# A change to a kernel

A Trainium2 kernel in raw Bass for eight cores. Each change is traced through the code before it is run; then its result is given, and at the end why.

## The inputs

From the reference program:

~~~python
kernel_name = 'mk_dlrm_tower_d1_rec_r8_9b49f5'
~~~

The reference program's inputs, by name, type and shape, before any split over the cores:

~~~text
dense_ctx: float32 [1024, 16]
ids: int32 [1024, 39]
tbl_0: float32 [1250, 16]
tbl_1: float32 [12500, 16]
tbl_2: float32 [1250, 16]
tbl_3: float32 [125000, 16]
tbl_4: float32 [12500, 16]
tbl_5: float32 [1000, 16]
tbl_6: float32 [12500, 16]
tbl_7: float32 [125000, 16]
tbl_8: float32 [1250, 16]
tbl_9: float32 [125000, 16]
tbl_10: float32 [1000, 16]
tbl_11: float32 [12500, 16]
tbl_12: float32 [1000, 16]
tbl_13: float32 [1250, 16]
tbl_14: float32 [125000, 16]
tbl_15: float32 [1250, 16]
tbl_16: float32 [12500, 16]
tbl_17: float32 [1000, 16]
tbl_18: float32 [125000, 16]
tbl_19: float32 [1250, 16]
tbl_20: float32 [1000, 16]
tbl_21: float32 [125000, 16]
tbl_22: float32 [125000, 16]
tbl_23: float32 [1000, 16]
tbl_24: float32 [125000, 16]
tbl_25: float32 [1000, 16]
tbl_26: float32 [12500, 16]
tbl_27: float32 [125000, 16]
tbl_28: float32 [125000, 16]
tbl_29: float32 [1000, 16]
tbl_30: float32 [12500, 16]
tbl_31: float32 [125000, 16]
tbl_32: float32 [1000, 16]
tbl_33: float32 [125000, 16]
tbl_34: float32 [12500, 16]
tbl_35: float32 [125000, 16]
tbl_36: float32 [12500, 16]
tbl_37: float32 [125000, 16]
tbl_38: float32 [1000, 16]
W_top1: float32 [400, 512]
b_top1: float32 [512]
W_top2: float32 [512, 256]
b_top2: float32 [256]
W_top3: float32 [256, 1]
L0_rec_f0: float32 [1521, 128]
L0_rec_f1: float32 [4992, 128]
L0_rec_f2: float32 [4992, 128]
~~~

## The kernel

This version passes the check below.

~~~python
from contextlib import ExitStack
import concourse.bass as bass
from concourse import mybir
ALU = mybir.AluOpType
ACT = mybir.ActivationFunctionType
AX = mybir.AxisListType
F32 = mybir.dt.float32
F32R = mybir.dt.float32r
I32 = mybir.dt.int32
CORES = 8
BATCH = 1024
ROWS = BATCH // CORES
P = 128
F = 39
D = 16
M = 128
CR = P // D
CHUNKS = ROWS // CR
BLOCKS = [[0], [1]] + [[c, c + 1] for c in range(2, CHUNKS - 2, 2)] + [[CHUNKS - 2], [CHUNKS - 1]]
NB = len(BLOCKS)
WIDEST = 2 * P
HID1, HID2 = 512, 256
H1T, H2T = HID1 // P, HID2 // P
SH = 3
L0 = 7
XP = F + 1
KR = SH * XP
COPIES = -(-(KR + SH * (L0 - 1)) // F)
PARTS = ((0, 3), (3, 6), (6, 7))
NP = len(PARTS)
FIELDS_AT_ONCE = {1: 13, 2: 8}
GATHERS = [-(-F // FIELDS_AT_ONCE[len(b)]) for b in BLOCKS]
GATHERS_BEFORE = 15
GATHERS_IN = [4, 3, 5, 5, 5, 5, 0, 0, 0, 0]
assert GATHERS_BEFORE + sum(GATHERS_IN) == sum(GATHERS) and len(GATHERS_IN) == NB
GATHER0 = [sum(GATHERS[:b]) for b in range(NB)]
ONCHIP = 2
IDS_FIRST = GATHER0[ONCHIP]
FG = FIELDS_AT_ONCE[1]
FU = 4
GROUPS = -(-F // FU)
UNITS = [(b, c, g) for b in range(NB) for g in range(GROUPS) for c in BLOCKS[b]]
UNIT0 = [sum(GROUPS * len(x) for x in BLOCKS[:b]) for b in range(NB)]
UR = 5
PR = 8
AR = 2
W1_PIECES = [(0, 8), (8, 16), (16, 24), (24, 32), (32, 36), (36, F)]
HALF = P // 2
HR = CR // 2
WARM_FIRST, WARM_SECOND = 10, 1
W1_BY_POOL = {12: (4, 5)}
LATE_FROM, LATE_AT_ONCE = 5, 3
def fields_of(g):
    return min(FU, F - FU * g)
ALONE = {0: (1, 3, 5, 6, 8), 1: (1, 3, 5, 7, 9), CHUNKS - 2: (3, 5, 7, 8, 9), CHUNKS - 1: (3, 5, 7, 8)}
def on_vector(c, g):
    if g == 0:
        return False
    if c in ALONE:
        return g in ALONE[c]
    return c % 2 == 0
VECTOR = [u for u in UNITS if on_vector(*u[1:])]
VECTOR_OF = {c: [u for u in VECTOR if u[1] == c] for c in range(CHUNKS)}
SUMMED = [c for c in range(CHUNKS) if VECTOR_OF[c]]
SEEDS = [u for u in UNITS if u[1] in SUMMED and u[2] == 0]
POOLED = [u for u in UNITS if u not in VECTOR and u not in SEEDS]
POOLED_OF = {c: [u for u in POOLED if u[1] == c] for c in range(CHUNKS)}
BY_POOL = [c for c in range(CHUNKS) if POOLED_OF[c]]
LAST = CHUNKS - 1
MIXED = [c for c in BY_POOL if c in SUMMED]
JOINED = [c for c in MIXED if c < 2]
FOLDED = [c for c in BY_POOL if c not in MIXED or c in JOINED]
BY_VECTOR = [c for c in SUMMED if c not in JOINED]
MERGE_GROUPS = (4,)
MERGED = {(b, c, g): (b, c, g + 1) for b in range(2, NB) for c in BLOCKS[b][1:] for g in MERGE_GROUPS}
SUMMANDS_OF = {c: [u for u in POOLED_OF[c] if u not in MERGED and u != UNITS[-1]] for c in range(CHUNKS)}
ADDED = [u for u in POOLED if u in SUMMANDS_OF[u[1]][1:]]
def weighed(u, fields=None):
    at = VECTOR.index(u)
    return sum(fields_of(v[2]) for v in VECTOR[:at]) + (fields_of(u[2]) if fields is None else fields)
def additions(u):
    mine = SUMMANDS_OF[u[1]]
    return ADDED.index(mine[1] if u == mine[0] else u) + 1
def merges(b):
    return [u for u in MERGED if u[0] == b]
def width(b):
    return P * len(BLOCKS[b])
def row0(b):
    return CR * BLOCKS[b][0]
def gather_rows(b, i):
    at = FIELDS_AT_ONCE[len(BLOCKS[b])]
    return min(at, F - at * i) * CR * len(BLOCKS[b])
PE_TURN, PE_G, PE_L0 = 1, 9.5, (5, 6, 8)
DVE_Z, DVE_M0, DVE_SUMS = (0, 0.5, 1.5), 8, 8.5
POOL_JOIN = 0
ACT_COLS, ACT_M0, ACT_G = 1, 7.5, (9.5, 9.5)
FIRST_TURN, FIRST_ROT, FIRST_M0, FIRST_DIAG = 1, 3, (8, 8), 6
FIRST_SPREAD, FIRST_COLS = 0, 1
FIRST_Z, FIRST_L0 = (3, 3, 4), (6, 7, 8)
W1_AFTER = {2: (3,)}
ACT_DIAG, MERGE_LATER = 6.5, 3
def place(b, tenths):
    return int(tenths * len(BLOCKS[b]) * GROUPS / 10)
def parts_at(b, tenths, first):
    return [t if b == 0 else place(b, t) for t in (first if b == 0 else tenths)]
def cin_tower(nc, a, out):
    with ExitStack() as ctx:
        def sb(name, shape, dt=F32):
            return ctx.enter_context(nc.sbuf_tensor(name, shape, dt))
        def ps(name, shape):
            return ctx.enter_context(nc.psum_tensor(name, shape, F32))
        def sem(name):
            return ctx.enter_context(nc.semaphore(name))
        w0 = sb("w0", [P, L0, M])
        w1_hi = sb("w1_hi", [P, F, M], F32R)
        w1_lo = sb("w1_lo", [P, F, M], F32R)
        w2 = sb("w2", [P, F, M])
        wt1 = sb("wt1", [P, 3, HID1])
        wt1_ctx = sb("wt1_ctx", [D, HID1])
        wt2 = sb("wt2", [P, H1T, HID2])
        wt3 = sb("wt3", [P, H2T])
        bt1 = sb("bt1", [P, H1T])
        bt2 = sb("bt2", [P, H2T])
        ident = sb("ident", [P, P])
        mask = sb("mask", [P, HR])
        warm = sb("warm", [P, 1])
        ids = sb("ids", [P, 2, sum(GATHERS)], I32)
        at_row = sb("at_row", [P, sum(GATHERS)], I32)
        emb = sb("emb", [P, sum(GATHERS), D])
        ctx_t = sb("ctx_t", [D, ROWS])
        row_sel = sb("row_sel", [P, CR])
        field_sel = sb("field_sel", [P, P // CR])
        e_x = sb("e_x", [P, F // FG, P])
        x_wrap = sb("x_wrap", [P, 4 * F])
        x_base = sb("x_base", [P, KR])
        base_sb = sb("base_sb", [P, P])
        x_rot = sb("x_rot", [P, 2, L0 + 1, WIDEST])
        z = sb("z", [P, L0, WIDEST])
        m0_hi = sb("m0_hi", [P, 2, WIDEST], F32R)
        m0_lo = sb("m0_lo", [P, 2, WIDEST], F32R)
        x_cols = sb("x_cols", [P, CHUNKS, F])
        prod = sb("prod", [P, PR, FU, M])
        acc_p = sb("acc_p", [P, AR, FU, M])
        half = sb("half", [P, 2, M])
        acc_v = sb("acc_v", [P, AR, FU, M])
        m1 = sb("m1", [P, CHUNKS, M])
        x_diag = sb("x_diag", [P, CHUNKS, F + 1, HR])
        g2 = sb("g2", [P, F + 1, ROWS])
        sums0 = sb("sums0", [P, ROWS])
        sums2 = sb("sums2", [P, ROWS])
        h1 = sb("h1", [P, H1T, ROWS])
        h2 = sb("h2", [P, H2T, ROWS])
        y = sb("y", [1, ROWS])
        w1_in = g2[:, 0:F]
        w0_swapped = prod[:, 0:2].rearrange("p a f m -> p (a f) m")[:, 0:L0]
        u_ps = ps("u_ps", [P, UR, FU * M])
        m0_ps = ps("m0_ps", [P, 512])
        g_ps = [ps("g_ps_low", [P, 512]), ps("g_ps_high", [P, 512])]
        x_dram = {b: nc.dram_tensor(f"x_block{b}", (COPIES * F, CR * len(BLOCKS[b]), D), F32, kind="Internal").ap()
                  for b in range(ONCHIP, NB)}
        s_ids_first = sem("s_ids_first")
        s_ids = sem("s_ids")
        s_at_row = sem("s_at_row")
        s_ident = sem("s_ident")
        s_warm = sem("s_warm")
        s_sel = sem("s_sel")
        s_e_x = sem("s_e_x")
        s_wrap = sem("s_wrap")
        s_rot = sem("s_rot")
        s_base_sb = sem("s_base_sb")
        s_gather = [sem(f"s_gather{col}") for col in range(sum(GATHERS))]
        s_stored = {b: sem(f"s_stored{b}") for b in range(ONCHIP, NB)}
        s_x = {b: sem(f"s_x{b}") for b in range(ONCHIP, NB)}
        s_x_rest = {b: sem(f"s_x_rest{b}") for b in range(ONCHIP, NB)}
        s_w0_in = sem("s_w0_in")
        s_masks = sem("s_masks")
        s_w1_in = [sem(f"s_w1_in{p}") for p in range(len(W1_PIECES))]
        s_w0 = sem("s_w0")
        s_w1_hi = sem("s_w1_hi")
        s_w1_lo = [sem(f"s_w1_lo{p}") for p in range(len(W1_PIECES))]
        s_mask_field = sem("s_mask_field")
        s_late = sem("s_late")
        s_turned = sem("s_turned")
        s_cols = sem("s_cols")
        s_z = sem("s_z")
        s_l0 = sem("s_l0")
        s_m0_hi = sem("s_m0_hi")
        s_m0_lo = sem("s_m0_lo")
        s_sums0 = sem("s_sums0")
        s_u = sem("s_u")
        s_acc = sem("s_acc")
        s_prod = sem("s_prod")
        s_add = sem("s_add")
        s_merged = sem("s_merged")
        s_half = sem("s_half")
        s_fold = sem("s_fold")
        s_seed = sem("s_seed")
        s_join = sem("s_join")
        s_last = sem("s_last")
        s_sum_half = sem("s_sum_half")
        s_sum = sem("s_sum")
        s_diag = sem("s_diag")
        s_g = sem("s_g")
        s_g2 = sem("s_g2")
        s_l2 = sem("s_l2")
        s_z2 = sem("s_z2")
        s_h1_ps = sem("s_h1_ps")
        s_h1_act = sem("s_h1_act")
        s_h2_act = sem("s_h2_act")
        s_h1 = sem("s_h1")
        s_h2_ps = sem("s_h2_ps")
        s_h2 = sem("s_h2")
        s_y_ps = sem("s_y_ps")
        s_y = sem("s_y")
        s_out = sem("s_out")
        LATE = [*((w2[:, lo:hi], a["w2"][:, lo:hi]) for lo, hi in W1_PIECES),
                (wt1[:], a["wt1"]), (wt1_ctx[:], a["wt1_ctx"]), (wt2[:], a["wt2"]),
                (wt3[:], a["wt3"]), (bt1[:], a["bt1"]), (bt2[:], a["bt2"]), (ctx_t[:], a["ctx"])]
        assert len(LATE) <= LATE_AT_ONCE * (NB - LATE_FROM)
        def load_w1(eng, p):
            lo, hi = W1_PIECES[p]
            half = (lo + hi + 1) // 2
            eng.dma_start(w1_in[:, lo:half], a["w1"][:, lo:half]).then_inc(s_w1_in[p], 16)
            eng.dma_start(w1_in[:, half:hi], a["w1"][:, half:hi]).then_inc(s_w1_in[p], 16)
        def load_w0(eng, dst, src):
            half = L0 // 2
            eng.dma_start(dst[0:KR, 0:half], src[:, 0:half]).then_inc(s_w0_in, 16)
            eng.dma_start(dst[0:KR, half:L0], src[:, half:L0]).then_inc(s_w0_in, 16)
        def h1_bank(m):
            return (u_ps[:, (len(UNITS) - UR + m) % UR] if m else m0_ps)[:, 0:ROWS]
        base_ps = m0_ps[:, 2 * P:3 * P]
        def rotated(k0, k1):
            j, at = (0, k0) if k1 <= 3 else (1, k0 - 3)
            return g_ps[j][:, P * at:P * (at + k1 - k0)].rearrange("p (k n) -> p k n", n=P)
        def wait_m1(eng, c):
            if c in BY_VECTOR:
                eng.wait_ge(s_sum, BY_VECTOR.index(c) + 1)
            else:
                eng.wait_ge(s_fold, FOLDED.index(c) + 1)
        def wait_bank(eng, i):
            u = UNITS[i]
            if on_vector(*u[1:]):
                eng.wait_ge(s_acc, weighed(u))
            elif u in SEEDS:
                eng.wait_ge(s_seed, SEEDS.index(u) + 1)
            else:
                eng.wait_ge(s_prod, POOLED.index(u) + 1)
        block = ctx.enter_context(nc.Block())
        @block.sync
        def _(sp):
            def store_x(b):
                rows, at = CR * len(BLOCKS[b]), FIELDS_AT_ONCE[len(BLOCKS[b])]
                for i in range(GATHERS[b]):
                    n, col = gather_rows(b, i), GATHER0[b] + i
                    sp.wait_ge(s_gather[col], 16)
                    sp.dma_start(bass.AP(x_dram[b].tensor, at * i * rows * D, [[D, n], [F * rows * D, COPIES], [1, D]]),
                                 emb[0:n, col, :].unsqueeze(1).broadcast_to([n, COPIES, D])).then_inc(s_stored[b], 16)
            def load_x(b):
                sp.wait_ge(s_stored[b], 16 * GATHERS[b])
                if b >= ONCHIP + 2:
                    sp.wait_ge(s_z, NP * (b - 1))
                    sp.wait_ge(s_turned, b - 1)
                n, slot = width(b), b % 2
                k1 = PARTS[0][1]
                for k, done in ((range(0, k1), s_x[b]), (None, s_x[b]), (range(k1, L0), s_x_rest[b])):
                    if k is None:
                        sp.dma_start(x_rot[0:KR, slot, L0, 0:n],
                                     bass.AP(x_dram[b].tensor, 0, [[0, SH], [n, XP], [1, n]])).then_inc(done, 16)
                    else:
                        sp.dma_start(x_rot[0:KR, slot, k.start:k.stop, 0:n],
                                     bass.AP(x_dram[b].tensor, SH * n * k.start, [[n, KR], [SH * n, len(k)], [1, n]]))\
                            .then_inc(done, 16)
            sp.dma_start(ids[:, :, 0:IDS_FIRST], a["ids"][:, :, 0:IDS_FIRST]).then_inc(s_ids_first, 16)
            sp.dma_start(ident[:], a["ident"]).then_inc(s_ident, 16)
            sp.dma_start(mask[:], a["mask"]).then_inc(s_masks, 16)
            sp.dma_start(ids[:, :, IDS_FIRST:], a["ids"][:, :, IDS_FIRST:]).then_inc(s_ids, 16)
            store_x(ONCHIP)
            for b in range(ONCHIP, NB):
                load_x(b)
                if b >= LATE_FROM:
                    for dst, src in LATE[LATE_AT_ONCE * (b - LATE_FROM):LATE_AT_ONCE * (b - LATE_FROM + 1)]:
                        sp.dma_start(dst, src).then_inc(s_late, 16)
                if b + 1 < NB:
                    store_x(b + 1)
            sp.wait_ge(s_y, 1)
            sp.dma_start(out, y[:]).then_inc(s_out, 16)
            sp.wait_ge(s_out, 16)
        @block.gpsimd
        def _(pool):
            def gather(b, i):
                n, col = gather_rows(b, i), GATHER0[b] + i
                nc.gpsimd.indirect_dma_start(
                    emb[0:n, col, :], None, a["tables"],
                    bass.IndirectOffsetOnAxis(ap=at_row[0:n, col:col + 1], axis=0)).then_inc(s_gather[col], 16)
            def add(u):
                b, c, g = u
                n, nth = fields_of(g), SUMMANDS_OF[c].index(u)
                place_in = BY_POOL.index(c)
                slot = place_in % AR
                pool.wait_ge(s_prod, POOLED.index(u) + 1)
                for merged in (v for v in MERGED if MERGED[v] == u):
                    pool.wait_ge(s_merged, list(MERGED).index(merged) + 1)
                if nth == 1:
                    if place_in >= AR:
                        old = BY_POOL[place_in - AR]
                        if old in FOLDED:
                            pool.wait_ge(s_half, FOLDED.index(old) + 1)
                        else:
                            pool.wait_ge(s_join, MIXED.index(old) + 1)
                    before = prod[:, POOLED.index(SUMMANDS_OF[c][0]) % PR, 0:n]
                else:
                    pool.wait_ge(s_add, additions(SUMMANDS_OF[c][nth - 1]))
                    before = acc_p[:, slot, 0:n]
                nc.gpsimd.tensor_tensor(acc_p[:, slot, 0:n], before, prod[:, POOLED.index(u) % PR, 0:n], ALU.add)\
                    .then_inc(s_add, 1)
            def fold(c):
                nth, slot = FOLDED.index(c), BY_POOL.index(c) % AR
                pool.wait_ge(s_add, additions(SUMMANDS_OF[c][-1]))
                if c in JOINED:
                    pool.wait_ge(s_acc, weighed(VECTOR_OF[c][-1]))
                    nc.gpsimd.tensor_tensor(acc_p[:, slot], acc_p[:, slot], acc_v[:, SUMMED.index(c) % AR], ALU.add)\
                        .then_inc(s_join, 1)
                    pool.wait_ge(s_join, MIXED.index(c) + 1)
                if nth > 0:
                    pool.wait_ge(s_fold, nth)
                nc.gpsimd.tensor_tensor(half[:], acc_p[:, slot, 0:2], acc_p[:, slot, 2:4], ALU.add).then_inc(s_half, 1)
                pool.wait_ge(s_half, nth + 1)
                nc.gpsimd.tensor_tensor(m1[:, c], half[:, 0], half[:, 1], ALU.add).then_inc(s_fold, 1)
            def w1_low(p):
                lo, hi = W1_PIECES[p]
                pool.wait_ge(s_w1_hi, p + 1)
                nc.gpsimd.tensor_tensor(w1_lo[:, lo:hi], w1_in[:, lo:hi], w1_hi[:, lo:hi].bitcast(F32),
                                        ALU.subtract).then_inc(s_w1_lo[p], 1)
            pool.wait_ge(s_ids_first, 16)
            nc.gpsimd.tensor_tensor(at_row[:, 0:IDS_FIRST], ids[:, 0, 0:IDS_FIRST], ids[:, 1, 0:IDS_FIRST], ALU.add)\
                .then_inc(s_at_row, 1)
            pool.wait_ge(s_at_row, 1)
            todo = [(b, i) for b in range(NB) for i in range(GATHERS[b])]
            for n in range(GATHERS_BEFORE):
                if n == IDS_FIRST:
                    pool.wait_ge(s_ids, 16)
                    nc.gpsimd.tensor_tensor(at_row[:, IDS_FIRST:], ids[:, 0, IDS_FIRST:], ids[:, 1, IDS_FIRST:], ALU.add)\
                        .then_inc(s_at_row, 1)
                    pool.wait_ge(s_at_row, 2)
                gather(*todo.pop(0))
                for p in W1_BY_POOL.get(n, ()):
                    w1_low(p)
            for b in range(NB):
                mine = [u for u in POOLED if u[0] == b]
                for n, u in enumerate(mine):
                    if u in ADDED:
                        add(u)
                    share = GATHERS_IN[b]
                    for _ in range(share * (n + 1) // len(mine) - share * n // len(mine)):
                        gather(*todo.pop(0))
                    if u[1] in FOLDED and u[1] not in JOINED and u == POOLED_OF[u[1]][-1]:
                        fold(u[1])
                    if b > 0 and n == POOL_JOIN:
                        for c in BLOCKS[b - 1]:
                            if c in JOINED:
                                fold(c)
            assert not todo
        @block.scalar
        def _(act):
            def copy(dst, src, **kw):
                return nc.scalar.activation(dst, src, ACT.Copy, **kw)
            def move_cols(b):
                n, c0 = len(BLOCKS[b]), BLOCKS[b][0]
                act.wait_ge(s_turned, b + 1)
                if b < ONCHIP:
                    act.wait_ge(s_wrap, 2 * b + 1)
                copy(x_cols[:, c0:c0 + n, :], m0_ps[:, 0:F * n].rearrange("p (c f) -> p c f", f=F)).then_inc(s_cols, 1)
            def copy_base(b):
                act.wait_ge(s_rot, 3 * b + 1)
                if b > 0:
                    act.wait_ge(s_z, NP * b)
                copy(base_sb[0:KR], base_ps[0:KR]).then_inc(s_base_sb, 1)
            def m0_high(b):
                act.wait_ge(s_l0, b + 1)
                if b >= 2:
                    act.wait_ge(s_u, UNIT0[b - 1])
                copy(m0_hi[:, b % 2, 0:width(b)], m0_ps[:, 0:width(b)]).then_inc(s_m0_hi, 1)
            def move_g(b, j):
                n = len(BLOCKS[b])
                act.wait_ge(s_g, 2 * b + j + 1)
                to = g2[:, :, row0(b):row0(b) + CR * n].rearrange("p f (c j r) -> p c j f r", j=2, r=HR)[:, :, j]
                copy(to, g_ps[j][:, 0:n * (F + 1) * HR].rearrange("p (c f r) -> p c f r", c=n, r=HR))\
                    .then_inc(s_g2, 1)
            def diagonal(b):
                cs = slice(BLOCKS[b][0], BLOCKS[b][-1] + 1)
                act.wait_ge(s_cols, b + 1)
                for r in range(HR):
                    copy(x_diag[:, cs, 0:F, r], x_cols[:, cs, :], scale=mask[:, r:r + 1]).then_inc(s_diag, 1)
            def weigh(u):
                b, c, g = u
                i = UNITS.index(u)
                act.wait_ge(s_cols, b + 1)
                if u in SEEDS:
                    nth = SEEDS.index(u)
                    to, done = acc_v[:, nth % AR], s_seed
                    if nth >= AR:
                        old = SUMMED[nth - AR]
                        if old in JOINED:
                            act.wait_ge(s_join, MIXED.index(old) + 1)
                        else:
                            act.wait_ge(s_sum, BY_VECTOR.index(old) + 1)
                else:
                    nth = POOLED.index(u)
                    to, done = prod[:, nth % PR], s_prod
                    if nth >= PR:
                        if POOLED[nth - PR] in MERGED:
                            act.wait_ge(s_merged, list(MERGED).index(POOLED[nth - PR]) + 1)
                        else:
                            act.wait_ge(s_add, additions(POOLED[nth - PR]))
                act.wait_ge(s_u, i + 1)
                for f in range(fields_of(g)):
                    last = copy(to[:, f], u_ps[:, i % UR, M * f:M * (f + 1)],
                                scale=x_cols[:, c, FU * g + f:FU * g + f + 1])
                last.then_inc(done, 1)
            def w1_high(p):
                lo, hi = W1_PIECES[p]
                act.wait_ge(s_w1_in[p], 32)
                copy(w1_hi[:, lo:hi], w1_in[:, lo:hi]).then_inc(s_w1_hi, 1)
            act.wait_ge(s_warm, 1)
            copy(warm[:], warm[:])
            act.wait_ge(s_ids_first, 16)
            load_w0(act, w0, a["w0"])
            load_w0(act, w0_swapped, a["w0_swapped"])
            load_w1(act, 0)
            for p in range(1, len(W1_PIECES)):
                load_w1(act, p)
            w1_high(0)
            move_cols(0)
            copy_base(0)
            w1_high(1)
            w1_high(2)
            m0_high(0)
            w1_high(3)
            act.wait_ge(s_masks, 16)
            for b in range(NB):
                for n, u in enumerate(x for x in UNITS if x[0] == b):
                    if b + 1 < NB:
                        if n == place(b, ACT_COLS):
                            move_cols(b + 1)
                        if b == 0 and n == FIRST_ROT:
                            copy_base(1)
                        if n == (place(b, ACT_M0) if b > 0 else FIRST_M0[0]):
                            m0_high(b + 1)
                    if n == (FIRST_DIAG if b == 0 else place(b, ACT_DIAG) if b + 1 < NB else 0):
                        diagonal(b)
                    for j in range(2):
                        if 0 < b < NB - 2 and n == place(b, ACT_G[j]):
                            move_g(b - 1, j)
                    if u not in VECTOR:
                        weigh(u)
                    if b == 0 and n == 1:
                        w1_high(4)
                        w1_high(5)
            for b in range(NB - 3, NB):
                for j in range(2 if b < NB - 1 else 1):
                    move_g(b, j)
            act.wait_ge(s_late, 16 * len(LATE))
            for m in range(1, H1T, 2):
                act.wait_ge(s_h1_ps, m + 1)
                nc.scalar.activation(h1[:, m], h1_bank(m), ACT.Relu, bias=bt1[:, m:m + 1]).then_inc(s_h1_act, 1)
            act.wait_ge(s_h2_ps, 2)
            nc.scalar.activation(h2[:, 1], g_ps[0][:, 0:ROWS], ACT.Relu, bias=bt2[:, 1:2]).then_inc(s_h2_act, 1)
        @block.vector
        def _(dve):
            def products(b, p):
                k0, k1 = PARTS[p]
                n, w = KR, width(b)
                if b < ONCHIP:
                    if p < 2:
                        dve.wait_ge(s_rot, 3 * b + p + 2)
                    if p == 0:
                        dve.wait_ge(s_base_sb, b + 1)
                    shifted, base = rotated(k0, k1)[0:n], base_sb[0:n].unsqueeze(1)
                else:
                    if p == 0:
                        dve.wait_ge(s_x[b], 32)
                    if p == 1:
                        dve.wait_ge(s_x_rest[b], 16)
                    shifted, base = x_rot[0:n, b % 2, k0:k1, 0:w], x_rot[0:n, b % 2, L0:L0 + 1, 0:w]
                if b > 0:
                    dve.wait_ge(s_l0, b)
                nc.vector.tensor_tensor(z[0:n, k0:k1, 0:w], shifted, base.broadcast_to([n, k1 - k0, w]), ALU.mult)\
                    .then_inc(s_z, 1)
            def selectors():
                dve.wait_ge(s_ident, 16)
                nc.vector.tensor_reduce(row_sel[:], ident[:].rearrange("p (f r) -> p r f", r=CR), AX.X, ALU.add)\
                    .then_inc(s_sel, 1)
                nc.vector.tensor_reduce(field_sel[:], ident[:].rearrange("p (f r) -> p f r", r=CR), AX.X, ALU.add)\
                    .then_inc(s_sel, 1)
            def spread_rows(b, i):
                n, col = gather_rows(b, i), GATHER0[b] + i
                dve.wait_ge(s_gather[col], 16)
                dve.wait_ge(s_sel, 2)
                if b > 0:
                    dve.wait_ge(s_turned, b)
                nc.vector.tensor_tensor(e_x[0:n, i].rearrange("p (r d) -> p r d", d=D),
                                        emb[0:n, col].unsqueeze(1).broadcast_to([n, CR, D]),
                                        row_sel[0:n].unsqueeze(2).broadcast_to([n, CR, D]), ALU.mult).then_inc(s_e_x, 1)
            def wrap_cols(b):
                dve.wait_ge(s_turned, b + 1)
                if b > 0:
                    dve.wait_ge(s_rot, 3 * b)
                nc.vector.tensor_copy(x_wrap[:].rearrange("p (w f) -> p w f", f=F),
                                      m0_ps[:, 0:F].unsqueeze(1).broadcast_to([P, 4, F])).then_inc(s_wrap, 1)
                dve.wait_ge(s_wrap, 2 * b + 1)
                nc.vector.tensor_copy(x_base[:].rearrange("p (s f) -> p s f", f=XP),
                                      x_wrap[:, 0:XP].unsqueeze(1).broadcast_to([P, SH, XP])).then_inc(s_wrap, 1)
            def m0_low(b):
                w = width(b)
                dve.wait_ge(s_m0_hi, b + 1)
                nc.vector.tensor_tensor(m0_lo[:, b % 2, 0:w], m0_ps[:, 0:w], m0_hi[:, b % 2, 0:w].bitcast(F32),
                                        ALU.subtract).then_inc(s_m0_lo, 1)
            def layer0_sums(b):
                nc.vector.tensor_reduce(sums0[:, row0(b):row0(b) + CR * len(BLOCKS[b])],
                                        m0_ps[:, 0:width(b)].rearrange("p (r d) -> p r d", d=D), AX.X, ALU.add)\
                    .then_inc(s_sums0, 1)
            def weigh(u):
                b, c, g = u
                i, slot = UNITS.index(u), SUMMED.index(c) % AR
                nth = VECTOR_OF[c].index(u)
                dve.wait_ge(s_cols, b + 1)
                if nth == 0:
                    dve.wait_ge(s_seed, SUMMED.index(c) + 1)
                dve.wait_ge(s_u, i + 1)
                for f in range(fields_of(g)):
                    acc = acc_v[:, slot, f]
                    if nth > 0:
                        dve.wait_ge(s_acc, weighed(VECTOR_OF[c][nth - 1], f + 1))
                    nc.vector.scalar_tensor_tensor(acc, u_ps[:, i % UR, M * f:M * (f + 1)],
                                                   x_cols[:, c, FU * g + f:FU * g + f + 1], acc, ALU.mult, ALU.add)\
                        .then_inc(s_acc, 1)
            def merge(u):
                one, other = POOLED.index(u), POOLED.index(MERGED[u])
                dve.wait_ge(s_prod, max(one, other) + 1)
                nc.vector.tensor_tensor(prod[:, other % PR], prod[:, one % PR], prod[:, other % PR], ALU.add)\
                    .then_inc(s_merged, 1)
            def join(c, upto):
                acc = acc_v[:, SUMMED.index(c) % AR]
                dve.wait_ge(s_acc, weighed(VECTOR_OF[c][upto - 1]))
                dve.wait_ge(s_add, additions(SUMMANDS_OF[c][-1]))
                nc.vector.tensor_tensor(acc, acc, acc_p[:, BY_POOL.index(c) % AR], ALU.add).then_inc(s_join, 1)
            def add_last():
                n, acc = fields_of(UNITS[-1][2]), acc_v[:, SUMMED.index(LAST) % AR]
                dve.wait_ge(s_acc, weighed(VECTOR_OF[LAST][-1]))
                dve.wait_ge(s_prod, len(POOLED))
                nc.vector.tensor_tensor(acc[:, 0:n], acc[:, 0:n], prod[:, (len(POOLED) - 1) % PR, 0:n], ALU.add)\
                    .then_inc(s_last, 1)
            def sum_up(c):
                nth, acc = BY_VECTOR.index(c), acc_v[:, SUMMED.index(c) % AR]
                if c in MIXED:
                    dve.wait_ge(s_join, MIXED.index(c) + 1)
                else:
                    dve.wait_ge(s_acc, weighed(VECTOR_OF[c][-1]))
                nc.vector.tensor_tensor(acc[:, 0:2], acc[:, 0:2], acc[:, 2:4], ALU.add).then_inc(s_sum_half, 1)
                dve.wait_ge(s_sum_half, nth + 1)
                nc.vector.tensor_tensor(m1[:, c], acc[:, 0], acc[:, 1], ALU.add).then_inc(s_sum, 1)
            def w1_low(p):
                lo, hi = W1_PIECES[p]
                dve.wait_ge(s_w1_hi, p + 1)
                nc.vector.tensor_tensor(w1_lo[:, lo:hi], w1_in[:, lo:hi], w1_hi[:, lo:hi].bitcast(F32),
                                        ALU.subtract).then_inc(s_w1_lo[p], 1)
            nc.vector.memset(warm[:], 0.0).then_inc(s_warm, 1)
            selectors()
            dve.wait_ge(s_masks, 16)
            nc.vector.tensor_copy(x_diag[:, :, F, :], mask[:].unsqueeze(1).broadcast_to([P, CHUNKS, HR]))\
                .then_inc(s_mask_field, 1)
            spread_rows(0, 0)
            dve.wait_ge(s_w0_in, 64)
            nc.vector.tensor_tensor(w0[0:KR], w0[0:KR], w0_swapped[0:KR], ALU.add).then_inc(s_w0, 1)
            spread_rows(0, 1)
            spread_rows(0, 2)
            wrap_cols(0)
            w1_low(0)
            for p in range(NP):
                products(0, p)
            w1_low(1)
            w1_low(2)
            m0_low(0)
            layer0_sums(0)
            for b in range(NB):
                for n, u in enumerate(x for x in UNITS if x[0] == b):
                    if b == 0 and n == FIRST_SPREAD:
                        for i in range(GATHERS[1]):
                            spread_rows(1, i)
                    if b == 0 and n == FIRST_COLS:
                        wrap_cols(1)
                    if b + 1 < NB:
                        for p in range(NP):
                            if n == parts_at(b, DVE_Z, FIRST_Z)[p]:
                                products(b + 1, p)
                        if n == (place(b, DVE_M0) if b > 0 else FIRST_M0[1]):
                            m0_low(b + 1)
                        if n == place(b, DVE_SUMS):
                            layer0_sums(b + 1)
                    for merged in merges(b):
                        if n == UNITS.index(MERGED[merged]) - UNIT0[b] + MERGE_LATER:
                            merge(merged)
                    if b == NB - 1 and n == 0:
                        for c in BLOCKS[b - 1]:
                            join(c, len(VECTOR_OF[c]))
                            sum_up(c)
                    for p in W1_AFTER.get(n, ()) if b == 0 else ():
                        w1_low(p)
                    if u in VECTOR:
                        weigh(u)
                        if u[1] in BY_VECTOR and u[1] not in MIXED and u == VECTOR_OF[u[1]][-1]:
                            sum_up(u[1])
            add_last()
            dve.wait_ge(s_last, 1)
            join(LAST, len(VECTOR_OF[LAST]))
            sum_up(LAST)
            dve.wait_ge(s_g, 2 * NB)
            nc.vector.tensor_copy(g2[:, :, row0(NB - 1) + HR:row0(NB - 1) + CR],
                                  g_ps[1][:, 0:(F + 1) * HR].rearrange("p (f r) -> p f r", r=HR)).then_inc(s_g2, 1)
            dve.wait_ge(s_l2, 1)
            nc.vector.tensor_copy(sums2[:], g_ps[0][:, 0:ROWS]).then_inc(s_z2, 1)
            dve.wait_ge(s_late, 16 * len(LATE))
            for m in range(0, H1T, 2):
                dve.wait_ge(s_h1_ps, m + 1)
                nc.vector.tensor_scalar(h1[:, m], h1_bank(m), bt1[:, m:m + 1], 0.0, ALU.add, ALU.max).then_inc(s_h1, 1)
            dve.wait_ge(s_h2_ps, 1)
            nc.vector.tensor_scalar(h2[:, 0], g_ps[1][:, 0:ROWS], bt2[:, 0:1], 0.0, ALU.add, ALU.max).then_inc(s_h2, 1)
            dve.wait_ge(s_y_ps, 1)
            nc.vector.tensor_copy(y[:], m0_ps[0:1, 0:ROWS]).then_inc(s_y, 1)
        @block.tensor
        def _(pe):
            def place_cols(b, i):
                n = gather_rows(b, i)
                pe.wait_ge(s_e_x, GATHER0[b] + i + 1)
                if b > 0 and i == 0:
                    pe.wait_ge(s_sums0, b)
                last = nc.tensor.matmul(m0_ps[:, FG * i:FG * (i + 1)], e_x[0:n, i], field_sel[0:n, 0:FG],
                                        start=True, stop=True)
                if i == GATHERS[b] - 1:
                    last.then_inc(s_turned, 1)
            def rotate_x(b):
                pe.wait_ge(s_wrap, 2 * b + 2)
                pe.wait_ge(s_cols, b + 1)
                if b > 0:
                    pe.wait_ge(s_z, NP * b)
                nc.tensor.transpose(base_ps[0:KR], x_base[:], ident[:]).then_inc(s_rot, 1)
                for k in range(L0):
                    last = nc.tensor.transpose(rotated(k, k + 1)[0:KR, 0], x_wrap[:, SH * k:SH * k + KR], ident[:])
                    if k in (2, L0 - 1):
                        last.then_inc(s_rot, 1)
            def turn_x(b):
                pe.wait_ge(s_x[b], 32)
                if b > 0:
                    pe.wait_ge(s_sums0, b)
                for k in range(len(BLOCKS[b])):
                    last = nc.tensor.transpose(m0_ps[:, F * k:F * (k + 1)],
                                               x_rot[0:F, b % 2, L0, P * k:P * (k + 1)], ident[0:F, 0:F])
                last.then_inc(s_turned, 1)
            def layer0(b, p):
                w = width(b)
                if p == 0:
                    pe.wait_ge(s_cols, b + 1)
                    pe.wait_ge(s_w0, 1)
                pe.wait_ge(s_z, NP * b + p + 1)
                for k in range(*PARTS[p]):
                    last = nc.tensor.matmul(m0_ps[:, 0:w], w0[0:KR, k], z[0:KR, k, 0:w],
                                            start=(k == 0), stop=(k == L0 - 1))
                if p == NP - 1:
                    last.then_inc(s_l0, 1)
            def inner_products(i):
                b, c, g = UNITS[i]
                if i == UNIT0[b]:
                    pe.wait_ge(s_m0_hi, b + 1)
                lo, hi = FU * g, FU * g + fields_of(g)
                if b == 0:
                    piece = next(p for p, (f0, f1) in enumerate(W1_PIECES) if hi <= f1)
                    pe.wait_ge(s_w1_lo[piece], 1)
                if i >= UR:
                    wait_bank(pe, i - UR)
                cols = slice(P * BLOCKS[b].index(c), P * (BLOCKS[b].index(c) + 1))
                m_hi, m_lo = m0_hi[:, b % 2, cols], m0_lo[:, b % 2, cols]
                w_hi = w1_hi[:, lo:hi].rearrange("p f m -> p (f m)")
                w_lo = w1_lo[:, lo:hi].rearrange("p f m -> p (f m)")
                bank = u_ps[:, i % UR, 0:(hi - lo) * M]
                nc.tensor.matmul(bank, m_hi, w_hi, start=True, stop=False)
                nc.tensor.matmul(bank, m_hi, w_lo, start=False, stop=False)
                if i == UNIT0[b]:
                    pe.wait_ge(s_m0_lo, b + 1)
                nc.tensor.matmul(bank, m_lo, w_hi, start=False, stop=True).then_inc(s_u, 1)
            def layer2_sums(b):
                pe.wait_ge(s_diag, HR * (b + 1))
                if b == 0:
                    pe.wait_ge(s_mask_field, 1)
                else:
                    pe.wait_ge(s_g2, 2 * b)
                for c in BLOCKS[b]:
                    wait_m1(pe, c)
                n = (F + 1) * HR
                for k, c in enumerate(BLOCKS[b]):
                    for j in range(2):
                        on = slice(HALF * j, HALF * (j + 1))
                        last = nc.tensor.matmul(g_ps[j][:, n * k:n * (k + 1)], m1[on, c],
                                                x_diag[on, c].rearrange("p f r -> p (f r)"), start=True, stop=True)
                        if c == BLOCKS[b][-1]:
                            last.then_inc(s_g, 1)
            def layer2():
                pe.wait_ge(s_g2, 2 * NB)
                pe.wait_ge(s_late, 16 * len(LATE))
                for f in range(F):
                    last = nc.tensor.matmul(g_ps[0][:, 0:ROWS], w2[:, f], g2[:, f], start=(f == 0), stop=(f == F - 1))
                last.then_inc(s_l2, 1)
            def hidden1(m, k, values, w):
                last = nc.tensor.matmul(h1_bank(m), w[:, P * m:P * (m + 1)], values, start=(k == 0), stop=(k == 3))
                if k == 3:
                    last.then_inc(s_h1_ps, 1)
            def hidden2():
                for k in range(H1T):
                    if k % 2 == 0:
                        pe.wait_ge(s_h1, k // 2 + 1)
                    else:
                        pe.wait_ge(s_h1_act, k // 2 + 1)
                    for m in range(H2T):
                        last = nc.tensor.matmul(g_ps[1 - m][:, 0:ROWS], wt2[:, k, P * m:P * (m + 1)], h1[:, k],
                                                start=(k == 0), stop=(k == H1T - 1))
                        if k == H1T - 1:
                            last.then_inc(s_h2_ps, 1)
            def output():
                for k, half_done in enumerate((s_h2, s_h2_act)):
                    pe.wait_ge(half_done, 1)
                    last = nc.tensor.matmul(m0_ps[0:1, 0:ROWS], wt3[:, k:k + 1], h2[:, k],
                                            start=(k == 0), stop=(k == H2T - 1))
                last.then_inc(s_y_ps, 1)
            def keep_warm(n, bank, numbers):
                for _ in range(n):
                    nc.tensor.matmul(bank, ident[:], numbers, start=True, stop=True)
            pe.wait_ge(s_ident, 16)
            keep_warm(WARM_FIRST, u_ps[:, UR - 1, 0:P], ident[:])
            for i in range(GATHERS[0]):
                place_cols(0, i)
            rotate_x(0)
            for p in range(NP):
                layer0(0, p)
            keep_warm(WARM_SECOND, u_ps[:, UR - 1, 0:P], ident[:])
            for b in range(NB):
                for n in range(GROUPS * len(BLOCKS[b])):
                    if b + 1 < NB:
                        if b > 0 and n == place(b, PE_TURN):
                            turn_x(b + 1)
                        if b == 0 and n == FIRST_TURN:
                            for i in range(GATHERS[1]):
                                place_cols(1, i)
                        if b == 0 and n == FIRST_ROT:
                            rotate_x(1)
                        for p in range(NP):
                            if n == parts_at(b, PE_L0, FIRST_L0)[p]:
                                layer0(b + 1, p)
                    if 0 < b < NB - 2 and n == place(b, PE_G):
                        layer2_sums(b - 1)
                    inner_products(UNIT0[b] + n)
            layer2_sums(NB - 3)
            pe.wait_ge(s_late, 16 * len(LATE))
            pe.wait_ge(s_sums0, NB)
            for m in range(H1T):
                if m > 0:
                    wait_bank(pe, len(UNITS) - UR + m)
                hidden1(m, 0, sums0[:], wt1[:, 0])
            layer2_sums(NB - 2)
            for m in range(H1T):
                hidden1(m, 1, ctx_t[:], wt1_ctx)
            layer2_sums(NB - 1)
            layer2()
            for m in range(H1T):
                hidden1(m, 2, g2[:, F], wt1[:, 1])
            pe.wait_ge(s_z2, 1)
            for m in range(H1T):
                hidden1(m, 3, sums2[:], wt1[:, 2])
            hidden2()
            output()
def kernel(**inputs):
    import numpy as np
    import concourse.bacc as bacc
    from concourse.bass_utils import run_bass_kernel_spmd
    x = {k: np.asarray(v) for k, v in inputs.items()}
    tables = [x[f"tbl_{f}"] for f in range(F)]
    first_row = np.cumsum([0] + [len(t) for t in tables[:-1]]).astype(np.int32)
    fields = np.zeros((P, sum(GATHERS)), np.int64)
    rows = np.zeros((P, sum(GATHERS)), np.int64)
    for b in range(NB):
        n, at = CR * len(BLOCKS[b]), FIELDS_AT_ONCE[len(BLOCKS[b])]
        for i in range(GATHERS[b]):
            p = np.arange(gather_rows(b, i))
            fields[p, GATHER0[b] + i] = at * i + p // n
            rows[p, GATHER0[b] + i] = row0(b) + p % n
    f0 = x["L0_rec_f0"].reshape(F, F, M)
    field = np.arange(F)
    w0 = np.zeros((KR, L0, M), f0.dtype)
    w0_swapped = np.zeros((KR, L0, M), f0.dtype)
    for k in range(L0):
        for s in range(SH):
            other, on = (field + s + SH * k) % F, XP * s + field
            if s + SH * k <= F // 2:
                w0[on, k] = f0[field, other]
            if 0 < s + SH * k <= F // 2:
                w0_swapped[on, k] = f0[other, field]
    p = np.arange(P)
    shared = {
        "tables": np.concatenate(tables, axis=0),
        "w0": w0, "w0_swapped": w0_swapped,
        "w1": x["L0_rec_f1"].reshape(F, M, M).transpose(1, 0, 2),
        "w2": x["L0_rec_f2"].reshape(F, M, M).transpose(1, 0, 2),
        "wt1": x["W_top1"][:3 * M].reshape(3, M, HID1).transpose(1, 0, 2),
        "wt1_ctx": x["W_top1"][3 * M:],
        "wt2": x["W_top2"].reshape(H1T, P, HID2).transpose(1, 0, 2),
        "wt3": x["W_top3"].reshape(H2T, P).T,
        "bt1": x["b_top1"].reshape(H1T, P).T,
        "bt2": x["b_top2"].reshape(H2T, P).T,
        "ident": np.eye(P, dtype=np.float32),
        "mask": (p[:, None] // D % HR == np.arange(HR)[None, :]).astype(np.float32),
    }
    shared = {k: np.ascontiguousarray(v) for k, v in shared.items()}
    per_core = []
    for core in range(CORES):
        mine = slice(ROWS * core, ROWS * (core + 1))
        own = {"ids": np.stack([x["ids"][mine][rows, fields], first_row[fields]], axis=1),
               "ctx": np.ascontiguousarray(x["dense_ctx"][mine].T)}
        per_core.append({f"in_{k}": v for k, v in {**shared, **own}.items()})
    nc = bacc.Bacc("TRN2", target_bir_lowering=False, num_devices=CORES)
    args = {k[3:]: nc.dram_tensor(k, v.shape, mybir.dt.from_np(v.dtype), kind="ExternalInput").ap()
            for k, v in per_core[0].items()}
    out = nc.dram_tensor("out", (ROWS, 1), F32, kind="ExternalOutput").ap()
    cin_tower(nc, args, out.rearrange("r o -> o r"))
    r = run_bass_kernel_spmd(nc, per_core, core_ids=list(range(CORES)))
    return np.concatenate([r.results[core]["out"] for core in range(CORES)], axis=0)
~~~

## The check

Each version is built for the chip and then run in the instruction-level simulator with its race detector on. The run must end, and the outputs must be finite and agree with the reference within bounds. A version can fail by a data race, a semaphore race, a deadlock, NaN or inf, wrong values, a read of memory that it has not written, or a refusal by the build. The simulator fills memory that was never written with NaN and refuses most reads of bytes that still belong to an earlier tile. The race detector takes semaphore waits and drains, with what follows from them, as order. Queue order serves between TensorE's matmuls and transposes, except in the row-tile case below; on another engine it does not order a compute instruction's write after an earlier compute instruction's read, whatever the distance. It also counts as data races, when nothing orders them, two engines on one PSUM bank and 32-partition quadrant, reads included; two matmuls from different row tiles of one tiling mode into one bank and quadrant; and two Pool instructions in which different Q7 cores both read or both write the same 16 partitions, the cores being counted from each operand's start partition. A wait on an engine's compute instruction covers its earlier compute instructions. Most reads of SBUF or PSUM bytes last written under another tensor's name are refused, padding included.

## Change 1, to the kernel above

~~~diff
--- before.py
+++ after.py
@@ -45,6 +45,7 @@
 PR = 8
 AR = 2
 W1_PIECES = [(0, 8), (8, 16), (16, 24), (24, 32), (32, 36), (36, F)]
+W1_FROM_SP = 4
 HALF = P // 2
 HR = CR // 2
 WARM_FIRST, WARM_SECOND = 10, 1
@@ -274,6 +275,11 @@
             sp.dma_start(ident[:], a["ident"]).then_inc(s_ident, 16)
             sp.dma_start(mask[:], a["mask"]).then_inc(s_masks, 16)
             sp.dma_start(ids[:, :, IDS_FIRST:], a["ids"][:, :, IDS_FIRST:]).then_inc(s_ids, 16)
+            sp.wait_ge(s_w0_in, 64)
+            for p in range(1, W1_FROM_SP):
+                if p > 1:
+                    sp.wait_ge(s_w1_in[p - 2], 32)
+                load_w1(sp, p)
             store_x(ONCHIP)
             for b in range(ONCHIP, NB):
                 load_x(b)
@@ -426,13 +432,14 @@
             act.wait_ge(s_ids_first, 16)
             load_w0(act, w0, a["w0"])
             load_w0(act, w0_swapped, a["w0_swapped"])
+            act.wait_ge(s_w0_in, 32)
             load_w1(act, 0)
-            for p in range(1, len(W1_PIECES)):
-                load_w1(act, p)
             w1_high(0)
             move_cols(0)
             copy_base(0)
             w1_high(1)
+            for p in range(W1_FROM_SP, len(W1_PIECES)):
+                load_w1(act, p)
             w1_high(2)
             m0_high(0)
             w1_high(3)
~~~

### Trace

1. Hunks.
 - `W1_FROM_SP = 4`: a constant, splitting `W1_PIECES` into 1..3 and 4..5.
 - SP: `sp.wait_ge(s_w0_in, 64)`, then `load_w1(sp, p)` for p = 1, 2, 3, with waits on `s_w1_in[0]` and `s_w1_in[1]`, ahead of `store_x(ONCHIP)`. It writes `w1_in`, which is `g2[:, 0:F]`.
 - ACT: new `act.wait_ge(s_w0_in, 32)` before `load_w1(act, 0)`; the loop over pieces 1..5 is gone.
 - ACT: pieces 4 and 5 are loaded after `w1_high(1)`.

2. SP loads, by hand. p=1: fields 8..16, half = (8+16+1)//2 = 12, so DMAs of 8..12 and 12..16, each +16 on `s_w1_in[1]`. p=2: first `s_w1_in[0]` at 32, then 16..20 and 20..24. p=3: `s_w1_in[1]` at 32, then 24..28 and 28..32. ACT covers 0..8, then 32..34, 34..36, 36..38, 38..39. All 39 fields are written once, under `g2`. Each `s_w1_in[p]` gets two increments of 16, total 32, and every wait on it asks for 32. Both increments are needed there.

3. Could SP and ACT block each other? SP waits for 64 on `s_w0_in`; the four w0 DMAs are issued by ACT before its own new wait, and depend only on `s_ids_first`, which SP issued earlier. `w1_high(0)` needs piece 0, issued by ACT just above it. `w1_high(1)` needs piece 1 from SP, which needs only 64 on `s_w0_in`. SP's p=2 needs piece 0 and p=3 needs piece 1, both already in motion. `w1_high(2)` and `w1_high(3)` then follow. No cycle among these.

4. Do pieces 4 and 5 come late enough to stall Pool? Pool's `w1_low(4)` at n=12 waits `s_w1_hi` ≥ 5, and ACT reaches `w1_high(4)` in block 0 at n=1, after issuing both loads. What precedes it on ACT is `move_cols(0)`, `copy_base(0)`, `m0_high(0)`, and the first `weigh` calls, fed by gathers 0..2, which Pool issued long before n=12. `store_x(ONCHIP)` is merely later; its data sit in `emb` columns of their own. This closes.

5. Is the reuse of `g2` still ordered behind SP's writes? ACT waits 32 on every `s_w1_in[p]` before `w1_high`, and its `move_g` comes later on ACT. The `w1_low` readers raise `s_w1_lo[p]`, which PE awaits in block 0 before later `s_g` increments. `move_g` waits for `s_g`. Moving the issuer from ACT to SP leaves that chain intact.

6. Now `act.wait_ge(s_w0_in, 32)`. `load_w0` is called twice ahead of it, each with two `.then_inc(s_w0_in, 16)`: `w0[0:KR, 0:3]`, `w0[0:KR, 3:7]`, `w0_swapped[0:KR, 0:3]`, `w0_swapped[0:KR, 3:7]`. Nothing waits between the four issues, so all four are in flight and the total is 64. Which increments make 32?

7. The threshold is half the total. The first two DMAs may supply it, or the third and fourth, or parts of several. Does queue order fix the answer? The Trainium skill's DMA page says completion is not FIFO per issuing engine, and that two DMAs in flight sharing one semaphore can fill each other's count, with only the full amount telling that all landed. So 32 can be met by different sets of increments, on any schedule in which ACT reaches this line with four in flight.

8. Does anything downstream rest on the value? What follows is `load_w1(act, 0)` into `g2`, disjoint from `w0` and from `prod`, so no data is misread; DVE's reader waits 64. The ambiguity is in the wait itself, and the check lists that as a failure separate from data races. Elsewhere the code's DMA waits ask for a full total: `s_x[b]` 32 of 32, `s_stored[b]` 16·GATHERS[b], `s_late` all of them, with `s_ids_first` and `s_ids` kept apart.

9. Weighing: the SP and ACT reshuffle holds on data, order and progress. The one fault is the half-count wait on `s_w0_in`, met early on ACT, before any output exists. The forecast is a semaphore race there; the remaining doubt is whether the detector takes DMAs of one issuing queue as ordered.

Verdict before the run: it fails with a semaphore race (chance of passing: 13 in 100).

### Result

The version failed with a semaphore race.

~~~text
SemaphoreRace: Activation (I-574) waits for semaphore $176 s_w0_in >= 32, which can be met by Activation (I-569) (incremented it to 16), Activation (I-570) (incremented it to 32) and also by Activation (I-571) (incremented it to 48), Activation (I-572) (incremented it to 64): on hardware the wait may pass after either.
~~~

## Trying a fix

Steps 6 and 7 found this fault: I-569 and I-570 are the `w0` halves, I-571 and I-572 the `w0_swapped` halves, all issued before I-574 waits for 32. Issuing the swapped pair after that wait leaves two possible increments and keeps the staged loading.

~~~diff
--- before.py
+++ after.py
@@ -432,6 +432,6 @@
             act.wait_ge(s_ids_first, 16)
             load_w0(act, w0, a["w0"])
+            act.wait_ge(s_w0_in, 32)
             load_w0(act, w0_swapped, a["w0_swapped"])
-            act.wait_ge(s_w0_in, 32)
             load_w1(act, 0)
             w1_high(0)
~~~

Only the two `w0` halves can now supply 32; the `w0_swapped` increments are ordered after the wait. SP and DVE still wait for the full 64. ACT needs nothing from SP to reach the second pair, so no cycle appears, and `w1_high(0)` still follows its load. The remaining risk is a fault in the moved w1 loads that the first message hid; steps 2 to 5 argue against one, so a pass is likely. Chance of passing: 90 in 100.

The patched version passed the check.

The run confirms that the check now finds one set of increments for the 32; the patched version was not run on a chip. The patch cures the fault but adds more order than needed: the `w0_swapped` DMAs no longer overlap the `w0` ones. "ACT needs nothing from SP" is false: `act.wait_ge(s_ids_first, 16)` needs SP's first DMA, harmlessly, since SP issues it before waiting for anything.

## Why change 1 failed

A count names a set of DMAs only when no other increment in flight can help to meet it. The rule comes from the Trainium skill's DMA page and from the message. Before the change these lines were safe because the only wait on `s_w0_in` was DVE's, for the full total.

On a chip the wait may pass early, but what follows it is `load_w1(act, 0)` into `g2`, while the reader of `w0` still waits for 64. Only the pacing of the loads would shift; by the code no data is harmed. Not run on a chip.

The trace in hindsight. The forecast was right, and steps 6 and 7 decided it. Step 8 correctly separated the ambiguous wait from any misread data. Step 4 is false in its list, though its conclusion stands: at n=1 ACT also runs `move_cols(1)` ahead of `w1_high(4)`, and that needs gathers 3..5 besides 0..2, which Pool also issues before n=12. The list also leaves out `w1_high(0)` to `w1_high(3)`, of which pieces 1 to 3 now come from SP (step 3 covers them), and only one `weigh` call comes before `w1_high(4)`, at n=0, since the unit at n=1 is DVE's. Step 3's "both already in motion" is too strong for piece 0: SP may reach its wait for p=2 before ACT has issued that piece, harmlessly, since ACT needs only the w0 loads to reach it. Step 3's "only on `s_ids_first`" leaves out ACT's earlier `act.wait_ge(s_warm, 1)`, which is harmless because DVE's `memset` that meets it waits for nothing. The result settles the doubt left in step 9 for this wait: the detector does not take the increments of these DMAs of one issuing queue as ordered. The patched version keeps the SP and ACT reshuffle of the w1 loads and passed, which agrees with the clearing of it in steps 2 to 5.

To carry over. When a change adds a wait for part of a semaphore's total, look at each increment that the wait does not count. It is safe if it is ordered after the wait, or after the increments that the wait counts. If it is ordered after neither, it can help to meet the wait, and for DMAs a common issuing queue does not supply that order.
